# A change to a kernel

A Trainium2 kernel in Tile for eight cores. Each change is traced through the code before it is run; then its result is given, and at the end why.

## The inputs

From the reference program:

~~~python
kernel_name = 'mk_prb_d1_jaxref_r8_8176f8'
~~~

The reference program's inputs, by name, type and shape, before any split over the cores:

~~~text
L0_attn_h: bfloat16 [4, 512, 128]
L0_attn_Wq: bfloat16 [128, 1024]
L0_attn_Wk: bfloat16 [128, 1024]
L0_attn_Wv: bfloat16 [128, 1024]
L0_attn_Wo: bfloat16 [1024, 128]
L0_attn_gamma: bfloat16 [128]
L0_attn_beta: bfloat16 [128]
L0_ffn_router_w: bfloat16 [8, 128]
L0_ffn_gate_w: bfloat16 [8, 128, 256]
L0_ffn_gate_b: bfloat16 [8, 256]
L0_ffn_up_w: bfloat16 [8, 128, 256]
L0_ffn_up_b: bfloat16 [8, 256]
L0_ffn_down_w: bfloat16 [8, 256, 128]
L0_ffn_down_b: bfloat16 [8, 128]
~~~

## The kernel

This version passes the check below.

~~~python
import math
from concourse import bass, mybir
from concourse.libnrt import (
    PhysicalAddress,
    get_dma_mask_from_physical,
    logical_to_physical_core_id,
)
FP32 = mybir.dt.float32
BF16 = mybir.dt.bfloat16
U32 = mybir.dt.uint32
ACT = mybir.ActivationFunctionType
OP = mybir.AluOpType
AX = mybir.AxisListType
CORES = 8
P = 128
D = 128
NH = 8
DH = 64
TOK = 512
NE = 8
LN_EPS = 1e-5
SCALE = 1.0 / math.sqrt(DH)
def input_shard_spec():
    return {
        "L0_attn_h": (("core_a", "core_b"), None, None),
        "L0_attn_Wq": (None, "hbm"),
        "L0_attn_Wk": (None, "hbm"),
        "L0_attn_Wv": (None, "hbm"),
        "L0_attn_Wo": ("hbm", None),
    }
def _peer(arm, rank):
    logical = arm.logical - arm.logical % CORES + rank
    phys = logical_to_physical_core_id(logical, arm.node_id_4, trn_type="TRN2")
    return PhysicalAddress.from_phys(phys), get_dma_mask_from_physical(arm.pa.phys, phys)
def kernel(tc, ins, outs):
    from contextlib import ExitStack
    nc = tc.nc
    h = ins["L0_attn_h"]
    out = outs[0]
    groups = [list(range(CORES))]
    pid = nc.sync.partition_id()
    with ExitStack() as ctx:
        cp = ctx.enter_context(tc.sbuf_pool(name="const", bufs=1))
        wp = ctx.enter_context(tc.sbuf_pool(name="work", bufs=3))
        big = ctx.enter_context(tc.psum_pool(name="big", bufs=3))
        sm = ctx.enter_context(tc.psum_pool(name="sm", bufs=2))
        x = cp.tile([P, 4, D], BF16, name="x")
        half = pid % 2
        nc.sync.dma_start(
            out=x[:, 0:2, :], in_=h[0, bass.ds(half * 256, 256), :].rearrange("(p n) d -> p n d", n=2)
        )
        nc.sync.dma_start(
            out=x[:, 2:4, :],
            in_=h[0, bass.ds(256 - half * 256, 256), :].rearrange("(p n) d -> p n d", n=2),
        )
        wk = cp.tile([P, 512], BF16, name="wk")
        wq = cp.tile([P, 512], BF16, name="wq")
        wv = cp.tile([P, 512], BF16, name="wv")
        wo = cp.tile([P, 4, D], BF16, name="wo")
        nc.scalar.dma_start(out=wk[:], in_=ins["L0_attn_Wk"][:, :])
        nc.scalar.dma_start(out=wq[:], in_=ins["L0_attn_Wq"][:, :])
        nc.sync.dma_start(out=wv[:], in_=ins["L0_attn_Wv"][:, :])
        rw = cp.tile([NE, D], BF16, name="rw")
        nc.sync.dma_start(out=rw[:], in_=ins["L0_ffn_router_w"][:, :])
        gw = cp.tile([P, NE, 256], BF16, name="gw")
        uw = cp.tile([P, NE, 256], BF16, name="uw")
        dw = cp.tile([P, NE, 2, D], BF16, name="dw")
        gb = cp.tile([P, NE, 2], BF16, name="gb")
        ub = cp.tile([P, NE, 2], BF16, name="ub")
        db = cp.tile([NE, D], BF16, name="db")
        gam = cp.tile([P, D], BF16, name="gam")
        bet = cp.tile([P, D], BF16, name="bet")
        nc.sync.dma_start(out=gw[:], in_=ins["L0_ffn_gate_w"].rearrange("e d f -> d e f"))
        nc.sync.dma_start(out=uw[:], in_=ins["L0_ffn_up_w"].rearrange("e d f -> d e f"))
        nc.sync.dma_start(out=dw[:], in_=ins["L0_ffn_down_w"].rearrange("e (p c) d -> p e c d", c=2))
        nc.sync.dma_start(out=wo[:], in_=ins["L0_attn_Wo"].rearrange("(c p) d -> p c d", p=P))
        with nc.allow_non_contiguous_dma(reason="bias columns"):
            nc.sync.dma_start(out=gb[:], in_=ins["L0_ffn_gate_b"].rearrange("e (p c) -> p e c", c=2))
            nc.sync.dma_start(out=ub[:], in_=ins["L0_ffn_up_b"].rearrange("e (p c) -> p e c", c=2))
        nc.sync.dma_start(out=db[:], in_=ins["L0_ffn_down_b"][:, :])
        nc.sync.dma_start(out=gam[:], in_=ins["L0_attn_gamma"][:].partition_broadcast(P))
        nc.sync.dma_start(out=bet[:], in_=ins["L0_attn_beta"][:].partition_broadcast(P))
        nc.scalar.preload_act_table_set("natural_log_exp_and_others")
        eps = cp.tile([P, 1], FP32, name="eps")
        nc.vector.memset(eps[:], LN_EPS)
        mhalf = cp.tile([P, 2], FP32, name="mhalf")
        nc.vector.memset(mhalf[:], -0.5)
        ident = cp.tile([P, P], BF16, name="ident")
        identf = cp.tile([P, P], FP32, name="identf")
        ones = cp.tile([P, P], BF16, name="ones")
        nc.gpsimd.memset(ones[:], 1.0)
        nc.gpsimd.memset(ident[:], 0.0)
        nc.gpsimd.affine_select(
            out=ident[:], in_=ident[:], compare_op=OP.not_equal, fill=1.0, base=0,
            pattern=[[-1, P]], channel_multiplier=1,
        )
        nc.gpsimd.tensor_copy(identf[:], ident[:])
        iota = cp.tile([P, 2, NE], FP32, name="iota")
        for e in range(NE):
            nc.gpsimd.memset(iota[:, :, e], float(e))
        vaug = cp.tile([P, 4, NH, DH + 1], BF16, name="vaug")
        nc.gpsimd.memset(vaug[:, :, :, DH : DH + 1], 1.0)
        recv = cp.tile([P, CORES, 2 * D], BF16, name="recv")
        nc.gpsimd.memset(recv[:], 0.0)
        prcv = cp.tile([P, 2, D], BF16, name="prcv")
        st = cp.tile([P, 4, 6], FP32, name="st")
        mv = cp.tile([P, 4, 2], FP32, name="mv")
        rstd = cp.tile([P, 4], FP32, name="rstd")
        negm = cp.tile([P, 4], FP32, name="negm")
        xn = cp.tile([P, 4, D], BF16, name="xn")
        xnT = cp.tile([P, TOK], BF16, name="xnT")
        for hf in range(2):
            for t in (2 * hf, 2 * hf + 1):
                nc.vector.bn_stats(st[:, t, :], x[:, t, :])
                nc.vector.bn_aggr(mv[:, t, :], st[:, t, :])
            ts = slice(2 * hf, 2 * hf + 2)
            nc.scalar.activation(rstd[:, ts], mv[:, ts, 1], ACT.Ln, bias=eps[:, 0:1])
            nc.scalar.activation(rstd[:, ts], rstd[:, ts], ACT.Exp, scale=-0.5)
            for t in (2 * hf, 2 * hf + 1):
                nc.vector.tensor_scalar(
                    xn[:, t, :], x[:, t, :], mv[:, t, 0:1], rstd[:, t : t + 1], OP.subtract, OP.mult
                )
            pt = sm.tile([P, 256], BF16, name="sm")
            for k, t in enumerate((2 * hf, 2 * hf + 1)):
                nc.tensor.transpose(pt[:, k * P : (k + 1) * P], xn[:, t, :], ident[:])
            nc.vector.tensor_copy(xnT[:, hf * 256 : (hf + 1) * 256], pt[:])
        qT = cp.tile([P, 4, TOK], BF16, name="qT")
        kT = cp.tile([P, 4, TOK], BF16, name="kT")
        for c in range(4):
            pq = big.tile([P, 2, TOK], FP32, name="big")
            nc.tensor.matmul(pq[:, 0, :], lhsT=wk[:, c * P : (c + 1) * P], rhs=xnT[:], start=True, stop=True)
            nc.tensor.matmul(pq[:, 1, :], lhsT=wq[:, c * P : (c + 1) * P], rhs=xnT[:], start=True, stop=True)
            nc.vector.tensor_copy(kT[:, c, :], pq[:, 0, :])
            nc.vector.tensor_copy(qT[:, c, :], pq[:, 1, :])
        for t2 in range(2):
            pv = big.tile([P, 2, TOK], FP32, name="big")
            for k in range(2):
                t = 2 * t2 + k
                nc.tensor.matmul(pv[:, k, :], lhsT=xnT[:, t * P : (t + 1) * P], rhs=wv[:], start=True, stop=True)
                nc.vector.tensor_copy(
                    vaug[:, t, :, 0:DH], pv[:, k, :].rearrange("p (n d) -> p n d", n=NH)
                )
        rwT = cp.tile([P, NE], BF16, name="rwT")
        pr = sm.tile([P, NE], BF16, name="sm")
        nc.tensor.transpose(pr[:], rw[:], ident[0:NE, 0:NE])
        nc.vector.tensor_copy(rwT[:], pr[:])
        xT = cp.tile([P, 256], BF16, name="xT")
        pxt = sm.tile([P, 256], BF16, name="sm")
        for t in range(2):
            nc.tensor.transpose(pxt[:, t * P : (t + 1) * P], x[:, t, :], ident[:])
        nc.vector.tensor_copy(xT[:], pxt[:])
        pl = sm.tile([P, 3, NE], FP32, name="sm")
        nc.tensor.matmul(pl[:, 2, :], lhsT=ones[:], rhs=rwT[:], start=True, stop=True)
        for t in range(2):
            nc.tensor.matmul(pl[:, t, :], lhsT=xT[:, t * P : (t + 1) * P], rhs=rwT[:], start=True, stop=True)
        raw = cp.tile([P, 3, NE], FP32, name="raw")
        nc.vector.tensor_copy(raw[:], pl[:])
        nc.vector.tensor_scalar_mul(negm[:], mv[:, :, 0], -1.0)
        lg = cp.tile([P, 2, NE], FP32, name="lg")
        top = cp.tile([P, 2, 8], FP32, name="top")
        idx = cp.tile([P, 2, 8], U32, name="idx")
        idxf = cp.tile([P, 2, 2], FP32, name="idxf")
        nb = cp.tile([P, 2], FP32, name="nb")
        ex = cp.tile([P, 2, NE], FP32, name="ex")
        zs = cp.tile([P, 2], FP32, name="zs")
        m0 = cp.tile([P, 2, NE], FP32, name="m0")
        m1 = cp.tile([P, 2, NE], FP32, name="m1")
        pe = cp.tile([P, 2, NE], FP32, name="pe")
        ss = cp.tile([P, 2], FP32, name="ss")
        for t in range(2):
            nc.vector.scalar_tensor_tensor(
                lg[:, t, :], raw[:, 2, :], negm[:, t : t + 1], raw[:, t, :], OP.mult, OP.add
            )
            nc.vector.max(top[:, t, :], lg[:, t, :])
            nc.vector.max_index(idx[:, t, :], top[:, t, :], lg[:, t, :])
        nc.vector.scalar_tensor_tensor(nb[:], top[:, :, 0], -1.0, rstd[:, 0:2], OP.mult, OP.mult)
        for t in range(2):
            nc.scalar.activation(
                ex[:, t, :], lg[:, t, :], ACT.Exp, bias=nb[:, t : t + 1], scale=rstd[:, t : t + 1],
                accum_out=zs[:, t : t + 1],
            )
        nc.vector.tensor_copy(idxf[:], idx[:, :, 0:2])
        nc.vector.tensor_tensor(m0[:], iota[:], idxf[:, :, 0:1].to_broadcast([P, 2, NE]), OP.is_equal)
        nc.vector.tensor_tensor(m1[:], iota[:], idxf[:, :, 1:2].to_broadcast([P, 2, NE]), OP.is_equal)
        nc.vector.tensor_add(m0[:], m0[:], m1[:])
        nc.vector.tensor_mul(pe[:], ex[:], m0[:])
        nc.vector.reduce_sum(ss[:], pe[:], axis=AX.X)
        nc.vector.scalar_tensor_tensor(ss[:], zs[:], 1e-9, ss[:], OP.mult, OP.add)
        nc.vector.reciprocal(ss[:], ss[:])
        nc.vector.tensor_mul(pe[:], pe[:], ss[:].unsqueeze(2).to_broadcast([P, 2, NE]))
        peT = cp.tile([NE, 256], BF16, name="peT")
        ppt = sm.tile([NE, 256], FP32, name="sm")
        for t in range(2):
            nc.tensor.transpose(ppt[:, t * P : (t + 1) * P], pe[:, t, :], identf[:])
        nc.vector.tensor_copy(peT[:], ppt[:])
        at = cp.tile([P, 4, NH * DH], BF16, name="at")
        atT = cp.tile([P, 4, TOK], BF16, name="atT")
        rinv = cp.tile([P, NH, 4], FP32, name="rinv")
        for c in range(4):
            pt_c = cp.tile([P, 4, 2, TOK], BF16, name=f"pt{c}")
            for jc in range(4):
                ps = big.tile([P, 2, TOK], FP32, name="big")
                for k in range(2):
                    r = slice(k * DH, (k + 1) * DH)
                    nc.tensor.matmul(
                        ps[:, k, :], lhsT=kT[r, c, jc * P : (jc + 1) * P], rhs=qT[r, c, :],
                        start=True, stop=True,
                    )
                nc.scalar.activation(pt_c[:, jc, :, :], ps[:], ACT.Exp, scale=SCALE)
            for k in range(2):
                n = 2 * c + k
                po = sm.tile([P, 4, DH + 1], FP32, name="sm")
                for it in range(4):
                    for jc in range(4):
                        nc.tensor.matmul(
                            po[:, it, :], lhsT=pt_c[:, jc, k, it * P : (it + 1) * P], rhs=vaug[:, jc, n, :],
                            start=jc == 0, stop=jc == 3,
                        )
                nc.vector.reciprocal(rinv[:, n, :], po[:, :, DH])
                nc.vector.tensor_mul(
                    at[:, :, n * DH : (n + 1) * DH], po[:, :, 0:DH],
                    rinv[:, n, :].unsqueeze(2).to_broadcast([P, 4, DH]),
                )
            pa = sm.tile([P, TOK], BF16, name="sm")
            for it in range(4):
                nc.tensor.transpose(pa[:, it * P : (it + 1) * P], at[:, it, c * P : (c + 1) * P], ident[:])
            nc.vector.tensor_copy(atT[:, c, :], pa[:])
        pw = sm.tile([P, 4, D], FP32, name="sm")
        for it in (2, 3, 0, 1):
            for c in range(4):
                nc.tensor.matmul(
                    pw[:, it, :], lhsT=atT[:, c, it * P : (it + 1) * P], rhs=wo[:, c, :],
                    start=c == 0, stop=c == 3,
                )
        psend = cp.tile([P, 2, D], BF16, name="psend")
        y = cp.tile([P, 2, D], FP32, name="y")
        nc.vector.tensor_copy(psend[:], pw[:, 2:4, :])
        nc.vector.tensor_add(y[:], pw[:, 0:2, :], xn[:, 0:2, :])
        with tc.collective(replica_groups=groups, shared_outs=[prcv[:], recv[:]], sems=2) as cc:
            s_pair, s_all = cc.sems
            for arm in tc.SwitchCoreId([mybir.EngineType.Pool], n=512):
                rank = arm.logical % CORES
                pa_, mask = _peer(arm, rank ^ 1)
                cc.remote_dma(
                    prcv[:], psend[:], remote_sem=s_pair, pid=pa_.pnc, routing_id=pa_.rid, dma_engine_mask=mask
                )
            cc.wait_inc(s_pair, 16, acquire=[prcv[:]])
            gbf = cp.tile([P, NE, 2], FP32, name="gbf")
            ubf = cp.tile([P, NE, 2], FP32, name="ubf")
            nc.gpsimd.tensor_copy(gbf[:], gb[:])
            nc.gpsimd.tensor_copy(ubf[:], ub[:])
            hT = cp.tile([P, NE, 2, 256], BF16, name="hT")
            for e in range(NE):
                pg = big.tile([P, 2, 2, 256], FP32, name="big")
                for c in range(2):
                    nc.tensor.matmul(
                        pg[:, 0, c, :], lhsT=gw[:, e, c::2], rhs=xnT[:, 0:256], start=True, stop=True
                    )
                for c in range(2):
                    nc.tensor.matmul(
                        pg[:, 1, c, :], lhsT=uw[:, e, c::2], rhs=xnT[:, 0:256], start=True, stop=True
                    )
                sg = wp.tile([P, 2, 256], BF16, name="sg")
                for c in range(2):
                    nc.scalar.activation(sg[:, c, :], pg[:, 0, c, :], ACT.Silu, bias=gbf[:, e, c : c + 1])
                    nc.vector.scalar_tensor_tensor(
                        hT[:, e, c, :], pg[:, 1, c, :], ubf[:, e, c : c + 1], sg[:, c, :], OP.add, OP.mult
                    )
            ffn = cp.tile([P, 2, D], FP32, name="ffn")
            for t in range(2):
                pb = sm.tile([P, D], FP32, name="sm")
                nc.tensor.matmul(pb[:], lhsT=peT[:, t * P : (t + 1) * P], rhs=db[:], start=True, stop=True)
                nc.vector.tensor_add(ffn[:, t, :], pb[:], x[:, t, :])
                pd = big.tile([P, NE, D], FP32, name="big")
                for e in range(NE):
                    for c in range(2):
                        nc.tensor.matmul(
                            pd[:, e, :], lhsT=hT[:, e, c, t * P : (t + 1) * P], rhs=dw[:, e, c, :],
                            start=c == 0, stop=c == 1,
                        )
                for e in range(NE):
                    nc.vector.scalar_tensor_tensor(
                        ffn[:, t, :], pd[:, e, :], pe[:, t, e : e + 1], ffn[:, t, :], OP.mult, OP.add
                    )
            res = cp.tile([P, 2, D], BF16, name="res")
            nc.vector.tensor_add(y[:], y[:], prcv[:])
            st2 = cp.tile([P, 2, 6], FP32, name="st2")
            mv2 = cp.tile([P, 2, 2], FP32, name="mv2")
            rs2 = cp.tile([P, 2], FP32, name="rs2")
            for t in range(2):
                nc.vector.bn_stats(st2[:, t, :], y[:, t, :])
                nc.vector.bn_aggr(mv2[:, t, :], st2[:, t, :])
            nc.vector.tensor_scalar_add(rs2[:], mv2[:, :, 1], LN_EPS)
            nc.gpsimd.tensor_tensor(rs2[:], rs2[:], mhalf[:], OP.pow)
            for t in range(2):
                nc.gpsimd.tensor_add(ffn[:, t, :], ffn[:, t, :], bet[:])
                nc.vector.scalar_tensor_tensor(
                    y[:, t, :], y[:, t, :], mv2[:, t, 0:1], gam[:], OP.subtract, OP.mult
                )
                nc.vector.scalar_tensor_tensor(
                    res[:, t, :], y[:, t, :], rs2[:, t : t + 1], ffn[:, t, :], OP.mult, OP.add
                )
            for arm in tc.SwitchCoreId([mybir.EngineType.Pool], n=512):
                rank = arm.logical % CORES
                if rank == 0:
                    cc.wait_inc(s_all, 16 * 3 + 8 * 4, acquire=[recv[:]])
                else:
                    pa_, mask = _peer(arm, 0)
                    cc.remote_dma(
                        recv[:, rank, :], res[:].rearrange("p n d -> p (n d)"), remote_sem=s_all,
                        pid=pa_.pnc, routing_id=pa_.rid, dma_engine_mask=mask,
                    )
        rows = out[:, :, :].flatten_outer_dims().rearrange("(r p n) d -> p r (n d)", p=P, n=2)
        nc.scalar.dma_start(out=rows[:, 0, :], in_=res[:].rearrange("p n d -> p (n d)"))
        nc.sync.dma_start(out=rows[:, 1:CORES, :], in_=recv[:, 1:CORES, :])
~~~

## The check

Each version is built for the chip and then run in the instruction-level simulator with its race detector on. The run must end, and the outputs must be finite and agree with the reference within bounds. A version can fail by a data race, a semaphore race, a deadlock, NaN or inf, wrong values, a read of memory that it has not written, or a refusal by the build. The simulator fills memory that was never written with NaN and refuses most reads of bytes that still belong to an earlier tile. Tile gives a tile its slot at its first write; tiles of one tag take their slots in the order in which the code first writes them, while other ready work may be reordered; a deadlock over slots is found when the kernel is built. The race detector takes semaphore waits and drains, with what follows from them, as order. Queue order serves between TensorE's matmuls and transposes, except in the row-tile case below; on another engine it does not order a compute instruction's write after an earlier compute instruction's read, whatever the distance. It also counts as data races, when nothing orders them, two engines on one PSUM bank and 32-partition quadrant, reads included; two matmuls from different row tiles of one tiling mode into one bank and quadrant; and two Pool instructions in which different Q7 cores both read or both write the same 16 partitions, the cores being counted from each operand's start partition. A wait on an engine's compute instruction covers its earlier compute instructions. Most reads of SBUF or PSUM bytes last written under another tensor's name are refused, padding included.

## Change 1, to the kernel above

~~~diff
--- before.py
+++ after.py
@@ -19,6 +19,7 @@
 TOK = 512
 NE = 8
 LN_EPS = 1e-5
+WARM = 9
 SCALE = 1.0 / math.sqrt(DH)
 def input_shard_spec():
     return {
@@ -38,27 +39,23 @@
     h = ins["L0_attn_h"]
     out = outs[0]
     groups = [list(range(CORES))]
-    pid = nc.sync.partition_id()
     with ExitStack() as ctx:
         cp = ctx.enter_context(tc.sbuf_pool(name="const", bufs=1))
         wp = ctx.enter_context(tc.sbuf_pool(name="work", bufs=3))
+        dp = ctx.enter_context(tc.tile_pool(name="dram", bufs=1, space=bass.MemoryType.DRAM))
         big = ctx.enter_context(tc.psum_pool(name="big", bufs=3))
         sm = ctx.enter_context(tc.psum_pool(name="sm", bufs=2))
         x = cp.tile([P, 4, D], BF16, name="x")
-        half = pid % 2
         nc.sync.dma_start(
-            out=x[:, 0:2, :], in_=h[0, bass.ds(half * 256, 256), :].rearrange("(p n) d -> p n d", n=2)
-        )
-        nc.sync.dma_start(
-            out=x[:, 2:4, :],
-            in_=h[0, bass.ds(256 - half * 256, 256), :].rearrange("(p n) d -> p n d", n=2),
+            out=x[:].rearrange("p (f n) d -> p f (n d)", n=2),
+            in_=h[0, :, :].rearrange("(f p n) d -> p f (n d)", f=2, n=2),
         )
         wk = cp.tile([P, 512], BF16, name="wk")
         wq = cp.tile([P, 512], BF16, name="wq")
         wv = cp.tile([P, 512], BF16, name="wv")
         wo = cp.tile([P, 4, D], BF16, name="wo")
-        nc.scalar.dma_start(out=wk[:], in_=ins["L0_attn_Wk"][:, :])
-        nc.scalar.dma_start(out=wq[:], in_=ins["L0_attn_Wq"][:, :])
+        nc.sync.dma_start(out=wk[:], in_=ins["L0_attn_Wk"][:, :])
+        nc.sync.dma_start(out=wq[:], in_=ins["L0_attn_Wq"][:, :])
         nc.sync.dma_start(out=wv[:], in_=ins["L0_attn_Wv"][:, :])
         rw = cp.tile([NE, D], BF16, name="rw")
         nc.sync.dma_start(out=rw[:], in_=ins["L0_ffn_router_w"][:, :])
@@ -66,73 +63,157 @@
         uw = cp.tile([P, NE, 256], BF16, name="uw")
         dw = cp.tile([P, NE, 2, D], BF16, name="dw")
         gb = cp.tile([P, NE, 2], BF16, name="gb")
-        ub = cp.tile([P, NE, 2], BF16, name="ub")
+        ub = cp.tile([NE, 256], BF16, name="ub")
         db = cp.tile([NE, D], BF16, name="db")
         gam = cp.tile([P, D], BF16, name="gam")
         bet = cp.tile([P, D], BF16, name="bet")
+        nc.sync.dma_start(out=wo[:], in_=ins["L0_attn_Wo"].rearrange("(c p) d -> p c d", p=P))
         nc.sync.dma_start(out=gw[:], in_=ins["L0_ffn_gate_w"].rearrange("e d f -> d e f"))
         nc.sync.dma_start(out=uw[:], in_=ins["L0_ffn_up_w"].rearrange("e d f -> d e f"))
-        nc.sync.dma_start(out=dw[:], in_=ins["L0_ffn_down_w"].rearrange("e (p c) d -> p e c d", c=2))
-        nc.sync.dma_start(out=wo[:], in_=ins["L0_attn_Wo"].rearrange("(c p) d -> p c d", p=P))
+        nc.sync.dma_start(out=ub[:], in_=ins["L0_ffn_up_b"][:, :])
+        nc.sync.dma_start(out=db[:], in_=ins["L0_ffn_down_b"][:, :])
         with nc.allow_non_contiguous_dma(reason="bias columns"):
             nc.sync.dma_start(out=gb[:], in_=ins["L0_ffn_gate_b"].rearrange("e (p c) -> p e c", c=2))
-            nc.sync.dma_start(out=ub[:], in_=ins["L0_ffn_up_b"].rearrange("e (p c) -> p e c", c=2))
-        nc.sync.dma_start(out=db[:], in_=ins["L0_ffn_down_b"][:, :])
+        nc.sync.dma_start(out=dw[:], in_=ins["L0_ffn_down_w"].rearrange("e (p c) d -> p e c d", c=2))
         nc.sync.dma_start(out=gam[:], in_=ins["L0_attn_gamma"][:].partition_broadcast(P))
         nc.sync.dma_start(out=bet[:], in_=ins["L0_attn_beta"][:].partition_broadcast(P))
         nc.scalar.preload_act_table_set("natural_log_exp_and_others")
+        ones = cp.tile([P, TOK], BF16, name="ones")
+        nc.vector.memset(ones[:], 1.0)
         eps = cp.tile([P, 1], FP32, name="eps")
         nc.vector.memset(eps[:], LN_EPS)
+        ident = cp.tile([P, P], BF16, name="ident")
+        identf = cp.tile([P, P], FP32, name="identf")
+        nc.gpsimd.affine_select(
+            out=ident[:], in_=ones[:, 0:P], compare_op=OP.is_equal, fill=0.0, base=0,
+            pattern=[[-1, P]], channel_multiplier=1,
+        )
+        hp = nc.gpsimd.partition_id() % 2
+        hv = nc.vector.partition_id() % 2
         mhalf = cp.tile([P, 2], FP32, name="mhalf")
         nc.vector.memset(mhalf[:], -0.5)
-        ident = cp.tile([P, P], BF16, name="ident")
-        identf = cp.tile([P, P], FP32, name="identf")
-        ones = cp.tile([P, P], BF16, name="ones")
-        nc.gpsimd.memset(ones[:], 1.0)
-        nc.gpsimd.memset(ident[:], 0.0)
-        nc.gpsimd.affine_select(
-            out=ident[:], in_=ident[:], compare_op=OP.not_equal, fill=1.0, base=0,
-            pattern=[[-1, P]], channel_multiplier=1,
-        )
         nc.gpsimd.tensor_copy(identf[:], ident[:])
+        vaug = cp.tile([P, 4, NH, DH + 1], BF16, name="vaug")
+        nc.gpsimd.memset(vaug[:, :, :, DH : DH + 1], 1.0)
         iota = cp.tile([P, 2, NE], FP32, name="iota")
         for e in range(NE):
             nc.gpsimd.memset(iota[:, :, e], float(e))
-        vaug = cp.tile([P, 4, NH, DH + 1], BF16, name="vaug")
-        nc.gpsimd.memset(vaug[:, :, :, DH : DH + 1], 1.0)
         recv = cp.tile([P, CORES, 2 * D], BF16, name="recv")
-        nc.gpsimd.memset(recv[:], 0.0)
         prcv = cp.tile([P, 2, D], BF16, name="prcv")
+        warm = big.tile([P, 2, TOK], FP32, name="big")
+        for _ in range(WARM):
+            nc.tensor.matmul(warm[:, 0, :], lhsT=ones[:, 0:P], rhs=ones[:], start=True, stop=True)
         st = cp.tile([P, 4, 6], FP32, name="st")
-        mv = cp.tile([P, 4, 2], FP32, name="mv")
-        rstd = cp.tile([P, 4], FP32, name="rstd")
-        negm = cp.tile([P, 4], FP32, name="negm")
+        mv = cp.tile([P, 4, 3], FP32, name="mv")
         xn = cp.tile([P, 4, D], BF16, name="xn")
         xnT = cp.tile([P, TOK], BF16, name="xnT")
         for hf in range(2):
             for t in (2 * hf, 2 * hf + 1):
                 nc.vector.bn_stats(st[:, t, :], x[:, t, :])
-                nc.vector.bn_aggr(mv[:, t, :], st[:, t, :])
+                nc.vector.bn_aggr(mv[:, t, 0:2], st[:, t, :])
             ts = slice(2 * hf, 2 * hf + 2)
-            nc.scalar.activation(rstd[:, ts], mv[:, ts, 1], ACT.Ln, bias=eps[:, 0:1])
-            nc.scalar.activation(rstd[:, ts], rstd[:, ts], ACT.Exp, scale=-0.5)
+            nc.scalar.activation(mv[:, ts, 2], mv[:, ts, 1], ACT.Ln, bias=eps[:, 0:1])
+            nc.scalar.activation(mv[:, ts, 2], mv[:, ts, 2], ACT.Exp, scale=-0.5)
+        for hf in range(2):
             for t in (2 * hf, 2 * hf + 1):
                 nc.vector.tensor_scalar(
-                    xn[:, t, :], x[:, t, :], mv[:, t, 0:1], rstd[:, t : t + 1], OP.subtract, OP.mult
+                    xn[:, t, :], x[:, t, :], mv[:, t, 0:1], mv[:, t, 2:3], OP.subtract, OP.mult
                 )
             pt = sm.tile([P, 256], BF16, name="sm")
             for k, t in enumerate((2 * hf, 2 * hf + 1)):
                 nc.tensor.transpose(pt[:, k * P : (k + 1) * P], xn[:, t, :], ident[:])
-            nc.vector.tensor_copy(xnT[:, hf * 256 : (hf + 1) * 256], pt[:])
+            if hf == 0:
+                nc.scalar.copy(xnT[:, hf * 256 : (hf + 1) * 256], pt[:])
+            else:
+                nc.vector.tensor_copy(xnT[:, hf * 256 : (hf + 1) * 256], pt[:])
+        xo = cp.tile([P, 2, D], BF16, name="xo")
+        mvo = cp.tile([P, 2, 3], FP32, name="mvo")
+        xno = cp.tile([P, 2, D], BF16, name="xno")
+        xnTo = cp.tile([P, 256], BF16, name="xnTo")
+        nc.gpsimd.tensor_copy(xo[:], x[:, bass.ds(hp * 2, 2), :])
+        nc.gpsimd.tensor_copy(mvo[:], mv[:, bass.ds(hp * 2, 2), :])
+        nc.gpsimd.tensor_copy(xnTo[:], xnT[:, bass.ds(hp * 256, 256)])
+        nc.gpsimd.tensor_copy(xno[:], xn[:, bass.ds(hp * 2, 2), :])
+        rwT = cp.tile([P, NE], BF16, name="rwT")
+        xT = cp.tile([P, 256], BF16, name="xT")
+        raw = cp.tile([P, 3, NE], FP32, name="raw")
+        lg = cp.tile([P, 2, NE], FP32, name="lg")
+        top = cp.tile([P, 2, 8], FP32, name="top")
+        idx = cp.tile([P, 2, 8], U32, name="idx")
+        idxf = cp.tile([P, 2, 2], FP32, name="idxf")
+        ex = cp.tile([P, 2, NE], FP32, name="ex")
+        zs = cp.tile([P, 2], FP32, name="zs")
+        m0 = cp.tile([P, 2, NE], FP32, name="m0")
+        m1 = cp.tile([P, 2, NE], FP32, name="m1")
+        pe = cp.tile([P, 2, NE], FP32, name="pe")
+        ss = cp.tile([P, 2], FP32, name="ss")
+        peT = cp.tile([NE, 256], BF16, name="peT")
+        pdr = dp.tile([NE, 256], BF16, name="pdr")
+        pbc = cp.tile([P, NE, 256], BF16, name="pbc")
+        psel = cp.tile([NE, NE, 256], BF16, name="psel")
+        xnp = cp.tile([P, NE, 256], BF16, name="xnp")
+        def bc(ap):
+            return ap.unsqueeze(2).to_broadcast([P, 2, NE])
+        def router_logits():
+            pr = sm.tile([P, NE], BF16, name="sm")
+            nc.tensor.transpose(pr[:], rw[:], ident[0:NE, 0:NE])
+            nc.vector.tensor_copy(rwT[:], pr[:])
+            pxt = sm.tile([P, 256], BF16, name="sm")
+            for t in range(2):
+                nc.tensor.transpose(pxt[:, t * P : (t + 1) * P], xo[:, t, :], ident[:])
+            nc.vector.tensor_copy(xT[:], pxt[:])
+            pl = sm.tile([P, 3, NE], FP32, name="sm")
+            nc.tensor.matmul(pl[:, 2, :], lhsT=ones[:, 0:P], rhs=rwT[:], start=True, stop=True)
+            for t in range(2):
+                nc.tensor.matmul(pl[:, t, :], lhsT=xT[:, t * P : (t + 1) * P], rhs=rwT[:], start=True, stop=True)
+            nc.vector.tensor_copy(raw[:], pl[:])
+        def router_probs():
+            nc.gpsimd.tensor_tensor(m0[:], raw[:, 2:3, :].to_broadcast([P, 2, NE]), bc(mvo[:, :, 0]), OP.mult)
+            nc.gpsimd.tensor_tensor(lg[:], raw[:, 0:2, :], m0[:], OP.subtract)
+            for t in range(2):
+                nc.vector.max(top[:, t, :], lg[:, t, :])
+                nc.vector.max_index(idx[:, t, :], top[:, t, :], lg[:, t, :])
+            nc.vector.tensor_copy(idxf[:], idx[:, :, 0:2])
+            nc.gpsimd.tensor_tensor(lg[:], lg[:], bc(top[:, :, 0]), OP.subtract)
+            nc.gpsimd.tensor_tensor(lg[:], lg[:], bc(mvo[:, :, 2]), OP.mult)
+            nc.scalar.activation(ex[:], lg[:], ACT.Exp)
+            nc.vector.tensor_tensor(m0[:], iota[:], idxf[:, :, 0:1].to_broadcast([P, 2, NE]), OP.is_equal)
+            nc.vector.tensor_tensor(m1[:], iota[:], idxf[:, :, 1:2].to_broadcast([P, 2, NE]), OP.is_equal)
+            nc.gpsimd.tensor_tensor(m0[:], m0[:], m1[:], OP.add)
+            nc.gpsimd.tensor_tensor(pe[:], ex[:], m0[:], OP.mult)
+            nc.vector.reduce_sum(zs[:], ex[:], axis=AX.X)
+            nc.vector.reduce_sum(ss[:], pe[:], axis=AX.X)
+            nc.vector.scalar_tensor_tensor(ss[:], zs[:], 1e-9, ss[:], OP.mult, OP.add)
+            nc.vector.reciprocal(ss[:], ss[:])
+            nc.gpsimd.tensor_tensor(pe[:], pe[:], bc(ss[:]), OP.mult)
+            ppt = sm.tile([NE, 256], FP32, name="sm")
+            for t in range(2):
+                nc.tensor.transpose(ppt[:, t * P : (t + 1) * P], pe[:, t, :], identf[:])
+            nc.vector.tensor_copy(peT[:], ppt[:])
+            nc.sync.dma_start(out=pdr[:], in_=peT[:])
+            nc.sync.dma_start(
+                out=pbc[:].rearrange("p e t -> p (e t)"),
+                in_=pdr[:].rearrange("e t -> (e t)").partition_broadcast(P),
+            )
+            for e in range(NE):
+                nc.gpsimd.tensor_tensor(xnp[:, e, :], xnTo[:], pbc[:, e, :], OP.mult)
+                nc.gpsimd.tensor_scalar(psel[:, e, :], peT[:], identf[0:NE, e : e + 1], None, OP.mult)
         qT = cp.tile([P, 4, TOK], BF16, name="qT")
         kT = cp.tile([P, 4, TOK], BF16, name="kT")
-        for c in range(4):
+        at = cp.tile([P, 4, NH * DH], BF16, name="at")
+        atT = cp.tile([P, 4, TOK], BF16, name="atT")
+        rinv = cp.tile([P, NH, 4], FP32, name="rinv")
+        pts = [cp.tile([P, 4, 2, TOK], BF16, name=f"pt{c}") for c in range(4)]
+        def qk(c):
             pq = big.tile([P, 2, TOK], FP32, name="big")
             nc.tensor.matmul(pq[:, 0, :], lhsT=wk[:, c * P : (c + 1) * P], rhs=xnT[:], start=True, stop=True)
             nc.tensor.matmul(pq[:, 1, :], lhsT=wq[:, c * P : (c + 1) * P], rhs=xnT[:], start=True, stop=True)
-            nc.vector.tensor_copy(kT[:, c, :], pq[:, 0, :])
+            if c == 0:
+                nc.scalar.copy(kT[:, c, :], pq[:, 0, :])
+            else:
+                nc.vector.tensor_copy(kT[:, c, :], pq[:, 0, :])
             nc.vector.tensor_copy(qT[:, c, :], pq[:, 1, :])
-        for t2 in range(2):
+        def vproj(t2):
             pv = big.tile([P, 2, TOK], FP32, name="big")
             for k in range(2):
                 t = 2 * t2 + k
@@ -140,93 +221,73 @@
                 nc.vector.tensor_copy(
                     vaug[:, t, :, 0:DH], pv[:, k, :].rearrange("p (n d) -> p n d", n=NH)
                 )
-        rwT = cp.tile([P, NE], BF16, name="rwT")
-        pr = sm.tile([P, NE], BF16, name="sm")
-        nc.tensor.transpose(pr[:], rw[:], ident[0:NE, 0:NE])
-        nc.vector.tensor_copy(rwT[:], pr[:])
-        xT = cp.tile([P, 256], BF16, name="xT")
-        pxt = sm.tile([P, 256], BF16, name="sm")
-        for t in range(2):
-            nc.tensor.transpose(pxt[:, t * P : (t + 1) * P], x[:, t, :], ident[:])
-        nc.vector.tensor_copy(xT[:], pxt[:])
-        pl = sm.tile([P, 3, NE], FP32, name="sm")
-        nc.tensor.matmul(pl[:, 2, :], lhsT=ones[:], rhs=rwT[:], start=True, stop=True)
-        for t in range(2):
-            nc.tensor.matmul(pl[:, t, :], lhsT=xT[:, t * P : (t + 1) * P], rhs=rwT[:], start=True, stop=True)
-        raw = cp.tile([P, 3, NE], FP32, name="raw")
-        nc.vector.tensor_copy(raw[:], pl[:])
-        nc.vector.tensor_scalar_mul(negm[:], mv[:, :, 0], -1.0)
-        lg = cp.tile([P, 2, NE], FP32, name="lg")
-        top = cp.tile([P, 2, 8], FP32, name="top")
-        idx = cp.tile([P, 2, 8], U32, name="idx")
-        idxf = cp.tile([P, 2, 2], FP32, name="idxf")
-        nb = cp.tile([P, 2], FP32, name="nb")
-        ex = cp.tile([P, 2, NE], FP32, name="ex")
-        zs = cp.tile([P, 2], FP32, name="zs")
-        m0 = cp.tile([P, 2, NE], FP32, name="m0")
-        m1 = cp.tile([P, 2, NE], FP32, name="m1")
-        pe = cp.tile([P, 2, NE], FP32, name="pe")
-        ss = cp.tile([P, 2], FP32, name="ss")
-        for t in range(2):
-            nc.vector.scalar_tensor_tensor(
-                lg[:, t, :], raw[:, 2, :], negm[:, t : t + 1], raw[:, t, :], OP.mult, OP.add
+        def scores(c, jc):
+            ps = big.tile([P, 2, TOK], FP32, name="big")
+            for k in range(2):
+                r = slice(k * DH, (k + 1) * DH)
+                nc.tensor.matmul(
+                    ps[:, k, :], lhsT=kT[r, c, jc * P : (jc + 1) * P], rhs=qT[r, c, :],
+                    start=True, stop=True,
+                )
+            nc.scalar.activation(pts[c][:, jc, :, :], ps[:], ACT.Exp, scale=SCALE)
+        def pvmul(n):
+            c, k = divmod(n, 2)
+            po = sm.tile([P, 4, DH + 1], FP32, name="sm")
+            for it in range(4):
+                for jc in range(4):
+                    nc.tensor.matmul(
+                        po[:, it, :], lhsT=pts[c][:, jc, k, it * P : (it + 1) * P], rhs=vaug[:, jc, n, :],
+                        start=jc == 0, stop=jc == 3,
+                    )
+            nc.vector.reciprocal(rinv[:, n, :], po[:, :, DH])
+            nc.vector.tensor_mul(
+                at[:, :, n * DH : (n + 1) * DH], po[:, :, 0:DH],
+                rinv[:, n, :].unsqueeze(2).to_broadcast([P, 4, DH]),
             )
-            nc.vector.max(top[:, t, :], lg[:, t, :])
-            nc.vector.max_index(idx[:, t, :], top[:, t, :], lg[:, t, :])
-        nc.vector.scalar_tensor_tensor(nb[:], top[:, :, 0], -1.0, rstd[:, 0:2], OP.mult, OP.mult)
-        for t in range(2):
-            nc.scalar.activation(
-                ex[:, t, :], lg[:, t, :], ACT.Exp, bias=nb[:, t : t + 1], scale=rstd[:, t : t + 1],
-                accum_out=zs[:, t : t + 1],
-            )
-        nc.vector.tensor_copy(idxf[:], idx[:, :, 0:2])
-        nc.vector.tensor_tensor(m0[:], iota[:], idxf[:, :, 0:1].to_broadcast([P, 2, NE]), OP.is_equal)
-        nc.vector.tensor_tensor(m1[:], iota[:], idxf[:, :, 1:2].to_broadcast([P, 2, NE]), OP.is_equal)
-        nc.vector.tensor_add(m0[:], m0[:], m1[:])
-        nc.vector.tensor_mul(pe[:], ex[:], m0[:])
-        nc.vector.reduce_sum(ss[:], pe[:], axis=AX.X)
-        nc.vector.scalar_tensor_tensor(ss[:], zs[:], 1e-9, ss[:], OP.mult, OP.add)
-        nc.vector.reciprocal(ss[:], ss[:])
-        nc.vector.tensor_mul(pe[:], pe[:], ss[:].unsqueeze(2).to_broadcast([P, 2, NE]))
-        peT = cp.tile([NE, 256], BF16, name="peT")
-        ppt = sm.tile([NE, 256], FP32, name="sm")
-        for t in range(2):
-            nc.tensor.transpose(ppt[:, t * P : (t + 1) * P], pe[:, t, :], identf[:])
-        nc.vector.tensor_copy(peT[:], ppt[:])
-        at = cp.tile([P, 4, NH * DH], BF16, name="at")
-        atT = cp.tile([P, 4, TOK], BF16, name="atT")
-        rinv = cp.tile([P, NH, 4], FP32, name="rinv")
-        for c in range(4):
-            pt_c = cp.tile([P, 4, 2, TOK], BF16, name=f"pt{c}")
-            for jc in range(4):
-                ps = big.tile([P, 2, TOK], FP32, name="big")
-                for k in range(2):
-                    r = slice(k * DH, (k + 1) * DH)
-                    nc.tensor.matmul(
-                        ps[:, k, :], lhsT=kT[r, c, jc * P : (jc + 1) * P], rhs=qT[r, c, :],
-                        start=True, stop=True,
-                    )
-                nc.scalar.activation(pt_c[:, jc, :, :], ps[:], ACT.Exp, scale=SCALE)
-            for k in range(2):
-                n = 2 * c + k
-                po = sm.tile([P, 4, DH + 1], FP32, name="sm")
-                for it in range(4):
-                    for jc in range(4):
-                        nc.tensor.matmul(
-                            po[:, it, :], lhsT=pt_c[:, jc, k, it * P : (it + 1) * P], rhs=vaug[:, jc, n, :],
-                            start=jc == 0, stop=jc == 3,
-                        )
-                nc.vector.reciprocal(rinv[:, n, :], po[:, :, DH])
-                nc.vector.tensor_mul(
-                    at[:, :, n * DH : (n + 1) * DH], po[:, :, 0:DH],
-                    rinv[:, n, :].unsqueeze(2).to_broadcast([P, 4, DH]),
-                )
+        def turn(c):
             pa = sm.tile([P, TOK], BF16, name="sm")
             for it in range(4):
                 nc.tensor.transpose(pa[:, it * P : (it + 1) * P], at[:, it, c * P : (c + 1) * P], ident[:])
             nc.vector.tensor_copy(atT[:, c, :], pa[:])
+        qk(0)
+        scores(0, 0)
+        qk(1)
+        scores(0, 1)
+        scores(0, 2)
+        vproj(0)
+        scores(0, 3)
+        scores(1, 0)
+        vproj(1)
+        router_logits()
+        scores(1, 1)
+        scores(1, 2)
+        qk(2)
+        router_probs()
+        scores(1, 3)
+        scores(2, 0)
+        pvmul(0)
+        scores(2, 1)
+        pvmul(1)
+        qk(3)
+        turn(0)
+        scores(2, 2)
+        pvmul(2)
+        scores(2, 3)
+        pvmul(3)
+        scores(3, 0)
+        turn(1)
+        scores(3, 1)
+        pvmul(4)
+        scores(3, 2)
+        pvmul(5)
+        scores(3, 3)
+        turn(2)
+        pvmul(6)
+        pvmul(7)
+        turn(3)
+        nc.gpsimd.memset(recv[:], 0.0)
         pw = sm.tile([P, 4, D], FP32, name="sm")
-        for it in (2, 3, 0, 1):
+        for it in range(4):
             for c in range(4):
                 nc.tensor.matmul(
                     pw[:, it, :], lhsT=atT[:, c, it * P : (it + 1) * P], rhs=wo[:, c, :],
@@ -234,8 +295,8 @@
                 )
         psend = cp.tile([P, 2, D], BF16, name="psend")
         y = cp.tile([P, 2, D], FP32, name="y")
-        nc.vector.tensor_copy(psend[:], pw[:, 2:4, :])
-        nc.vector.tensor_add(y[:], pw[:, 0:2, :], xn[:, 0:2, :])
+        nc.vector.tensor_copy(psend[:], pw[:, bass.ds(2 - hv * 2, 2), :])
+        nc.vector.tensor_add(y[:], pw[:, bass.ds(hv * 2, 2), :], xno[:])
         with tc.collective(replica_groups=groups, shared_outs=[prcv[:], recv[:]], sems=2) as cc:
             s_pair, s_all = cc.sems
             for arm in tc.SwitchCoreId([mybir.EngineType.Pool], n=512):
@@ -246,42 +307,37 @@
                 )
             cc.wait_inc(s_pair, 16, acquire=[prcv[:]])
             gbf = cp.tile([P, NE, 2], FP32, name="gbf")
-            ubf = cp.tile([P, NE, 2], FP32, name="ubf")
             nc.gpsimd.tensor_copy(gbf[:], gb[:])
-            nc.gpsimd.tensor_copy(ubf[:], ub[:])
             hT = cp.tile([P, NE, 2, 256], BF16, name="hT")
-            for e in range(NE):
+            pd = sm.tile([P, 2, D], FP32, name="sm")
+            def gate_up(e):
                 pg = big.tile([P, 2, 2, 256], FP32, name="big")
                 for c in range(2):
-                    nc.tensor.matmul(
-                        pg[:, 0, c, :], lhsT=gw[:, e, c::2], rhs=xnT[:, 0:256], start=True, stop=True
-                    )
+                    nc.tensor.matmul(pg[:, 0, c, :], lhsT=gw[:, e, c::2], rhs=xnTo[:], start=True, stop=True)
                 for c in range(2):
-                    nc.tensor.matmul(
-                        pg[:, 1, c, :], lhsT=uw[:, e, c::2], rhs=xnT[:, 0:256], start=True, stop=True
-                    )
+                    nc.tensor.matmul(pg[:, 1, c, :], lhsT=uw[:, e, c::2], rhs=xnp[:, e, :], start=True, stop=False)
+                    nc.tensor.matmul(pg[:, 1, c, :], lhsT=ub[:, c::2], rhs=psel[:, e, :], start=False, stop=True)
                 sg = wp.tile([P, 2, 256], BF16, name="sg")
                 for c in range(2):
                     nc.scalar.activation(sg[:, c, :], pg[:, 0, c, :], ACT.Silu, bias=gbf[:, e, c : c + 1])
-                    nc.vector.scalar_tensor_tensor(
-                        hT[:, e, c, :], pg[:, 1, c, :], ubf[:, e, c : c + 1], sg[:, c, :], OP.add, OP.mult
-                    )
-            ffn = cp.tile([P, 2, D], FP32, name="ffn")
-            for t in range(2):
-                pb = sm.tile([P, D], FP32, name="sm")
-                nc.tensor.matmul(pb[:], lhsT=peT[:, t * P : (t + 1) * P], rhs=db[:], start=True, stop=True)
-                nc.vector.tensor_add(ffn[:, t, :], pb[:], x[:, t, :])
-                pd = big.tile([P, NE, D], FP32, name="big")
-                for e in range(NE):
+                nc.vector.tensor_mul(hT[:, e, :, :], pg[:, 1, :, :], sg[:])
+            def down(e):
+                for t in range(2):
                     for c in range(2):
                         nc.tensor.matmul(
-                            pd[:, e, :], lhsT=hT[:, e, c, t * P : (t + 1) * P], rhs=dw[:, e, c, :],
-                            start=c == 0, stop=c == 1,
+                            pd[:, t, :], lhsT=hT[:, e, c, t * P : (t + 1) * P], rhs=dw[:, e, c, :],
+                            start=False, stop=(e == NE - 1 and t == 1 and c == 1),
                         )
-                for e in range(NE):
-                    nc.vector.scalar_tensor_tensor(
-                        ffn[:, t, :], pd[:, e, :], pe[:, t, e : e + 1], ffn[:, t, :], OP.mult, OP.add
-                    )
+            for t in range(2):
+                nc.tensor.matmul(pd[:, t, :], lhsT=ident[:], rhs=xo[:, t, :], start=t == 0, stop=False)
+                nc.tensor.matmul(pd[:, t, :], lhsT=peT[:, t * P : (t + 1) * P], rhs=db[:], start=False, stop=False)
+                nc.tensor.matmul(pd[:, t, :], lhsT=ones[0:1, 0:P], rhs=bet[0:1, :], start=False, stop=False)
+            for e in range(NE):
+                gate_up(e)
+                if e >= 2:
+                    down(e - 2)
+            down(NE - 2)
+            down(NE - 1)
             res = cp.tile([P, 2, D], BF16, name="res")
             nc.vector.tensor_add(y[:], y[:], prcv[:])
             st2 = cp.tile([P, 2, 6], FP32, name="st2")
@@ -290,16 +346,14 @@
             for t in range(2):
                 nc.vector.bn_stats(st2[:, t, :], y[:, t, :])
                 nc.vector.bn_aggr(mv2[:, t, :], st2[:, t, :])
-            nc.vector.tensor_scalar_add(rs2[:], mv2[:, :, 1], LN_EPS)
+            nc.gpsimd.tensor_scalar(rs2[:], mv2[:, :, 1], LN_EPS, None, OP.add)
             nc.gpsimd.tensor_tensor(rs2[:], rs2[:], mhalf[:], OP.pow)
             for t in range(2):
-                nc.gpsimd.tensor_add(ffn[:, t, :], ffn[:, t, :], bet[:])
-                nc.vector.scalar_tensor_tensor(
-                    y[:, t, :], y[:, t, :], mv2[:, t, 0:1], gam[:], OP.subtract, OP.mult
-                )
-                nc.vector.scalar_tensor_tensor(
-                    res[:, t, :], y[:, t, :], rs2[:, t : t + 1], ffn[:, t, :], OP.mult, OP.add
-                )
+                nc.vector.tensor_scalar(
+                    y[:, t, :], y[:, t, :], mv2[:, t, 0:1], rs2[:, t : t + 1], OP.subtract, OP.mult
+                )
+            nc.gpsimd.tensor_tensor(y[:], y[:], gam[:].unsqueeze(1).to_broadcast([P, 2, D]), OP.mult)
+            nc.vector.tensor_add(res[:], y[:], pd[:])
             for arm in tc.SwitchCoreId([mybir.EngineType.Pool], n=512):
                 rank = arm.logical % CORES
                 if rank == 0:
~~~

### Trace

1. The diff, hunk by hunk.
- `WARM = 9`; a DRAM pool `dp`; x arrives by one DMA in natural order.
- wk and wq move to the sync queue; `ub` becomes [8,256]; loads are reordered.
- ones grows to [P,512]; ident comes from ones; per-engine `hp` and `hv`; nine warm matmuls into a big tile.
- rstd moves into `mv[:, :, 2]`; own-half copies xo, mvo, xno, xnTo.
- The router splits in two, with pdr, pbc, psel and xnp.
- Attention becomes helpers issued in an interleaved order; the recv memset comes later; pw is read at register offsets.
- In the FFN, probabilities scale the up input; one sm tile `pd` accumulates identity, db, bet and all experts.
- The tail has rs2 and gam on changed engines.

2. x load. `"(f p n) d -> p f (n d)"` with f=2, n=2 sends token 256f+2p+n to slot 2f+n. The old code put the own half in slots 0..1. Now the own half is slots 2h..2h+1, with h the parity. `bass.ds(hp * 2, 2)` gives 0:2 or 2:4 of 4, and `bass.ds(hp * 256, 256)` ends at 256 or 512 of 512. Bounds hold. Attention sums over all key slots, so natural order is harmless, as kT, vaug and scores share one order.

3. PSUM space: big is 3 slots of 2 banks, sm is 2 slots of 1 bank, total 8. `pd` [P,2,128] FP32 is 1 KiB and fits one bank. Warm uses `warm[:, 0, :]`, 512 FP32, one bank, never read; its operand ones is written by `nc.vector.memset(ones[:], 1.0)`. The SBUF additions pbc, psel and xnp are 4 KiB each and pts was already 4 x 8 KiB, so no limit is near.

4. ident: `affine_select(out=ident[:], in_=ones[:, 0:P], compare_op=OP.is_equal, fill=0.0` keeps 1 where p-i is 0 and puts 0 elsewhere. All of ident is written, then identf copies it. Fine.

5. mv: `bn_aggr(mv[:, t, 0:2]` writes columns 0,1, and the Ln writes column 2 from column 1. For hf=0 the scalar output touches elements 2 and 5, while vector's t=2 writes elements 6 and 7: disjoint bytes. mvo copies all three columns, all written by then. xnT[0:256] is written by ScalarE and the rest by VectorE; matmuls and the Pool copy read tracked tiles.

6. Is each Pool operand legal? xo, mvo, xnTo, xno, raw, lg, pe, peT, pbc and y are all in SBUF; ppt and pl are evacuated by VectorE first. Every Pool operand starts at partition 0, psel's 8-partition ones included, so core k keeps partitions 16k.. in each. No different cores meet on 16 partitions.

7. Router arithmetic. m0 = rowsum(w)*mean, lg = raw - m0, as before. `max` and `max_index` read lg before the in-place subtraction of `top[:, :, 0]`; the write-after-read crosses engines and is a tracked dependency. Scaling by rstd, then Exp, gives the old ex. zs is now reduce_sum of ex. ss = 1e-9*zs + sum(pe), then the reciprocal. Same values.

8. DRAM bounce. `nc.sync.dma_start(out=pdr[:], in_=peT[:])` writes 8x256, then pbc reads all 2048 elements broadcast. The Trainium skill's DMA page says two DMAs on one queue are not ordered and the second needs the first's semaphore. Does one exist? pdr is a pool tile, so the read after write is tracked and gets a wait. xnp[:, e, :] then reads pbc after its DMA. Closed by pdr coming from `dp.tile`.

9. Helper order, tested for reads before writers. scores(0,jc) need qk(0), first. scores(1,0) follows qk(1); scores(2,0) follows qk(2); scores(3,0) follows qk(3). pvmul(0) needs scores(0,0..3) and vproj(0), vproj(1): all earlier. pvmul(2) needs scores(1,3), earlier. pvmul(4) follows scores(2,3). pvmul(6) follows scores(3,3). turn(0), turn(1), turn(2) and turn(3) each follow their two pvmuls.

10. Slots. In sm, pr, pxt, pl, ppt, po0, po1, pa0 and so on take turns. Each is read by a VectorE copy or multiply that needs no later sm tile. ppt waits for the Pool chain, which needs raw, evacuated from pl before. The at writes of po0 and po1 free their slots before pa0. In big, ps is freed by its Exp and pq by two copies. Near the end: pa3, pw, then pd in pa3's slot, freed by the atT copy. No cycle is found.

11. Bank sharing. In qk(0) ScalarE reads bank 0 of pq and VectorE bank 1, different banks. In gate_up, ScalarE reads pg's first bank while TensorE may write the second. pg[:, 1, c, :]: c=0 start, then its bias accumulate, then c=1's start. That start clears the bits of the whole bank, but c=0 is already complete and data stays. Could the pairs be swapped by scheduling? Same-bank TensorE instructions of one tile keep queue order, so the group closes first.

12. pd. `start=t == 0` on the identity matmul clears the bank's bits over all four quadrants (M=128). pd[:, 0, :] is then written; db and bet add. For t=1 the start=False identity meets clear bits on columns 128..255 and overwrites, then db and bet add. down(0)..down(7) add: 8x2 matmuls per t. This is the skill's PSUM idiom of one first_mm per bank with disjoint columns. pd[:, 0, :] never carries stop=True; the same page states that last_mm has no observable effect. A stricter builder check is not shown.

13. Row tiles. Contractions are 128, 8 and 1, all starting at partition 0. K=8 and K=1 share row tile 0; K=128 is another mode. The check races only different row tiles of one mode, and no operand starts at 32, 64 or 96 in pd or pg. The K=64 pair in scores still writes separate banks through `ps[:, k, :]`.

14. FFN values. psel[e',e,t] = peT[e',t]*identf[e',e], so `lhsT=ub[:, c::2]` yields ub[e,2p+c]*pe. Added to uw on xnTo*pbc that is pe*(up+bias); times silu(gate), then down. Linear in pe, it equals the old weighting. bet enters as ones[0:1]^T times bet[0:1], x by identity, db by peT. Extra bf16 rounding of pe and xnp is on the order of the existing roundings. All of hT is written by one multiply per e with one PSUM input.

15. Exchange. psend reads slots 2-2h.., the peer's half, with 2-hv*2 in {0,2}; y takes slots 2h.. plus xno. Layout (p n) matches the peer's own. recv's memset still precedes the collective listing it in shared_outs, and it fills all columns the output DMA reads; s_pair and s_all lines are unchanged.

16. Tail. rs2 = (var+eps)^-0.5 on Pool; y becomes normalised, then times gam broadcast, then `tensor_add(res[:], y[:], pd[:])` with pd the only PSUM operand. Scalars mv2 and rs2 are both FP32. This equals the old formula.

17. Weighing. No fault is found. The riskiest new access is pd's shared-bank accumulation, closed by `start=t == 0` being the bank's only start and by queue order; next come the register offsets into SBUF and PSUM, closed by their range {0,2}. Left over is some unshown builder check or rounding tolerance. The forecast is that it passes.

Verdict before the run: it passes the check (chance of passing: 80 in 100).

### Result

The version passed the check.

## Why change 1 passed

A near version read memory that it had not written, or went out of bounds:

~~~text
concourse.bass_interp.WorkerFailure: Worker process crashed during simulation: 3 (exit code 1), 4 (exit code 1)
Worker 3 raised RuntimeError: Attempt to read data for sbuf tensor recv_162 (id: 27) accessed memory that's uninitialized
(The other workers' errors are in this exception's `raised`, and on stderr.)
~~~

From that version to this one:

~~~diff
--- before.py
+++ after.py
@@ -286,4 +286,5 @@
         pvmul(7)
         turn(3)
+        nc.gpsimd.memset(recv[:], 0.0)
         pw = sm.tile([P, 4, D], FP32, name="sm")
         for it in range(4):
~~~

The place that could most easily have broken is `recv`. The last DMA, `in_=recv[:, 1:CORES, :]`, runs on every core, but only rank 0 receives into that buffer: in the second switch each other rank takes the `else` arm and sends to `_peer(arm, 0)`. `cc.wait_inc(s_all, 16 * 3 + 8 * 4, acquire=[recv[:]])` stands only in rank 0's arm, and it announces a count rather than writing anything. On ranks 1 to 7 the sole local writer of `recv` is therefore `nc.gpsimd.memset(recv[:], 0.0)`.

The near version differs by exactly that line. Its message names `recv_162` as uninitialized on worker 3 and reports that workers 3 and 4 crashed; the final DMA is the likely reader, as no other line reads `recv` locally. The deciding rule is the check's: memory must be written before it is read.

The memset's new place is sound as well. It follows `turn(3)` but precedes `with tc.collective(...)`, whose `shared_outs=[prcv[:], recv[:]]` lists the buffer. The rows arriving at rank 0 therefore likely cannot be overwritten by zeros, which agrees with the pass. The shared bank of `pd` also holds: `start=t == 0` is its only start, and its two column ranges are disjoint.

On a chip. No chip run of this version is shown, and a pass in the simulator leaves that open.

The trace in hindsight. The forecast was right. Step 15 closes the place where the near version failed: the memset precedes the collective and covers columns 1 to 7. It does not say that ranks 1 to 7 have no other writer. One step is false. Step 17 says of the register offsets "closed by their range {0,2}", but `bass.ds(hp * 256, 256)` into `xnT` starts at 0 or 256, as step 2 has it; it stays within 512. Step 17 ranks `pd` riskiest and leaves `recv` out. Step 12's doubt about a stricter builder check and step 17's about rounding are settled by the pass, for this build and these inputs. Step 10's cycle search is by inspection, and the successful build confirms it. Step 11 leans on the scheduler keeping same-bank matmuls in order, which the values bear out.

To carry over. When the initial memset of a receive buffer is moved, check on each rank who writes every byte that the final store reads, above all on ranks that only send, and that the memset still comes before the collective that shares the buffer.
